# A change to a kernel

A Trainium2 kernel in raw Bass. Each change is traced through the code before it is run; then its result is given, and at the end why.

## The kernel

This version passes the check below. Parts that the changes do not touch are left out, as marked.

~~~python
from contextlib import ExitStack
import concourse.bass as bass
from concourse import mybir
ALU = mybir.AluOpType
ACT = mybir.ActivationFunctionType
F32 = mybir.dt.float32
BF16 = mybir.dt.bfloat16
AX_X = mybir.AxisListType.X
P = 128
B, S, D = 64, 64, 128
TILES = B * S // P
H, DH = 16, 64
INNER = H * DH
HALF_HEADS = H // 2
CH = INNER // P
E0, TOP0 = 64, 4
E1, I1 = 32, 64
GROUPS1, GSIZE1 = 4, 8
ROUTED_SCALING = 2.5
LN_EPS = 1e-5
MASK1 = -1e10
GATE, UP, DOWN, SHARED, SHARED_DOWN, ROUTER1, ROUTER0 = 0, 16, 32, 48, 50, 51, 52
BQ, BK, BV = 53, 54, 55
BLOCKS = 56
MASKED = -1e30
REGION = B * S + P
SLOTS0 = 192
BATCH = 4
BATCHES = SLOTS0 // BATCH
BANK = 512
SLOTS = 4
def head(hh):
    return 2 * (hh % HALF_HEADS) + hh // HALF_HEADS
class Steps:
    def __init__(self, sem, names, first=-1):
        self.sem, self.names, self.first = sem, names, first
    def at(self, name, it):
        return (it - self.first) * len(self.names) + self.names.index(name) + 1
    def wait(self, eng, name, it):
# ... lines 40 to 45 stand in the diff
        eng.sem_inc(self.sem, 1)
class Mem:
    def __init__(self, nc, ctx):
        self.nc, self.ctx = nc, ctx
    def sb(self, name, shape, dt=F32):
        return self.ctx.enter_context(self.nc.sbuf_tensor(name, shape, dt))
    def psum(self, name, shape, dt=F32):
        return self.ctx.enter_context(self.nc.psum_tensor(name, shape, dt))
    def sem(self, name):
        return self.ctx.enter_context(self.nc.semaphore(name))
def run_tiles(eng_loop, body, n=TILES, apart=1):
    body(-1, False, True)
    with eng_loop.Fori(0, n - apart) as it:
        body(it, True, True)
    for it in range(n - apart, n):
        body(it, True, it + 1 < n)
def setup(nc, m, w):
    g = {}
    g["x"] = m.sb("x_sb", [P, TILES, D])
    g["ctx"] = m.sb("ctx_sb", [P, TILES, D])
    g["ident"] = m.sb("ident", [P, P])
    g["neg_half"] = m.sb("neg_half", [P, 2])
    g["batch_sel"] = m.sb("batch_sel", [P, P], BF16)
    g["mask0"] = m.sb("mask0", [P, TILES, P], BF16)
    g["eps"] = m.sb("eps", [P, 2])
    g["tri"] = m.sb("tri", [P, GROUPS1, GROUPS1])
    g["before"] = m.sb("before", [P, P], BF16)
    g["ones"] = m.sb("ones", [P, P], BF16)
    g["zeros"] = m.sb("zeros", [P, D])
    g["expert_id"] = m.sb("expert_id", [P, E0])
    g["slot_id"] = m.sb("slot_id", [P, 2])
    g["starts"] = m.sb("starts", [P, TILES])
    g["base"] = m.sb("base", [P, E0])
    g["chosen"] = m.sb("chosen", [P, TILES, TOP0])
    g["position"] = m.sb("position", [P, TILES, TOP0])
    g["gates"] = m.sb("gates", [P, TILES, TOP0])
    g["first_row"] = m.sb("first_row", [P, E0])
    ids = m.sb("ids", [P, E0 + 2 + TILES], mybir.dt.int32)
    g["xs"] = nc.dram_tensor("expert_tokens", (E0 * REGION, D), F32).ap()
    g["ys"] = nc.dram_tensor("expert_outputs", (SLOTS0 * P, D), F32).ap()
    s_ids = m.sem("ids_made")
    g["tanh_g"] = m.sb("tanh_g", [P, 4])
    g["cols"] = m.sb("cols", [P, 4])
    g["wq0"] = m.sb("wq0", [P, INNER])
    g["wkv0"] = m.sb("wkv0", [P, 2 * INNER])
    g["wout0"] = m.sb("wout0", [P, CH, D])
    g["gain_o"] = m.sb("gain_o", [P, D])
    g["bias_o"] = m.sb("bias_o", [P, D])
    ident_one = m.sb("ident_one", [P, P])
    sel_low = m.sb("sel_low", [P, P])
    mask_raw = m.sb("mask_raw", [2, TILES, S], mybir.dt.uint8)
# ... lines 97 to 191 left out
def attention0(nc, m0, g):
    with ExitStack() as ctx:
# ... lines 194 to 213 left out
        PE = Steps(m.sem("a_pe"), ["s0", "s1", "s2", "s3", "x", "k0", "k1", "k2", "k3", "q0", "q1",
                                   "pt0", "pt1", "pt2", "pt3", "pv0", "pv1", "v0", "v1", "v2", "v3",
                                   "ot0", "ot1", "y"])
        SC = Steps(m.sem("a_act"), ["exp0", "exp1", "x", "exp2", "k0", "exp3", "k1", "k2", "k3", "q0", "q1",
                                    "pt0", "pt1", "pt2", "pt3", "ot0", "ot1"])
        VE = Steps(m.sem("a_dve"), ["stats", "go1", "aggr", "norm", "max0", "sub0", "max1", "sub1", "max2", "sub2",
                                    "max3", "sub3", "sum0", "sum1", "sum2", "sum3", "recip", "pv0", "pv1",
                                    "v0", "v1", "v2", "v3", "ystats", "go2", "yaggr", "ynorm"])
        PO = Steps(m.sem("a_pool"), ["r1", "r2", "r3", "r4", "r5", "r6", "r7", "y1", "y2", "g1", "g2", "x1"])
# ... lines 223 to 229 left out
        with nc.Block() as block:
            @block.tensor
            def _(pe):
# ... lines 233 to 236 left out
                def body(it, cur, nxt):
                    for q in range(4):
                        if not cur:
                            PE.skip(pe, f"s{q}", it)
                            continue
                        if q == 0:
                            SC.wait(pe, "q1", it - 1)
# ... lines 244 to 255 left out
                    def do(names, run, emit):
                        for n in names:
                            free(n, it)
                            if not run:
                                PE.skip(pe, n, it)
# ... lines 261 to 267 left out
                    def proj_k(n):
                        if n == "k0":
# ... lines 270 to 318 left out
                    do(["k0", "k1", "k2", "k3"], nxt, proj_k)
                    do(["q0", "q1"], nxt, proj_q)
                    do(["pt0", "pt1", "pt2", "pt3"], cur, t_probs)
                    do(["pv0", "pv1"], cur, pv)
                    do(["v0", "v1", "v2", "v3"], nxt, proj_v)
# ... lines 324 to 327 left out
            def _(act):
                def body(it, cur, nxt):
                    for n in SC.names:
                        runs = nxt if n[0] in "xkq" else cur
                        if not runs:
                            SC.skip(act, n, it)
# ... lines 334 to 367 left out
            def _(dve):
                def body(it, cur, nxt):
                    if nxt:
# ... lines 371 to 374 left out
                        dve.sem_inc(VE.sem, 1)
# ... lines 376 to 384 left out
                    else:
                        for n in ("stats", "go1", "aggr", "norm"):
                            VE.skip(dve, n, it)
                    if cur:
                        for q in range(4):
                            s4 = scores[:, q, :].rearrange("p (h j) -> p h j", h=4)
                            PE.wait(dve, f"s{q}", it)
                            if q == 0:
                                VE.wait(dve, "pv1", it - 1)
# ... lines 394 to 414 left out
                    else:
                        for n in VE.names[4:19]:
                            VE.skip(dve, n, it)
                    for n in ("v0", "v1", "v2", "v3"):
                        if not nxt:
                            VE.skip(dve, n, it)
# ... lines 421 to 424 left out
                    if cur:
# ... lines 426 to 429 left out
                        dve.sem_inc(VE.sem, 1)
# ... lines 431 to 436 left out
                    else:
                        for n in ("ystats", "go2", "yaggr", "ynorm"):
                            VE.skip(dve, n, it)
                run_tiles(nc.vector, body)
            @block.gpsimd
            def _(pool):
                def body(it, cur, nxt):
# ... lines 444 to 447 left out
                    if nxt:
                        VE.wait(pool, "aggr", it)
                        VE.wait(pool, "norm", it - 1)
                        chain("r1", pool.tensor_tensor(tmp[:, 0:2], mv[:, 0:2, 1], g["eps"][:, :], ALU.add))
                        chain("r2", pool.tensor_tensor(rstd[:, 0:2], tmp[:, 0:2], nh[:, :], ALU.pow))
# ... lines 453 to 457 left out
                    else:
                        for n in PO.names[:7]:
                            PO.skip(pool, n, it)
# ... lines 461 to 469 left out
                    else:
                        for n in PO.names[7:]:
                            PO.skip(pool, n, it)
# ... lines 473 to 519 left out
                    last = pe.matmul(bias_bank[:, 0:D], g["wT"][:, BV, k:k + 1].broadcast_to([P, P]),
                                     g["wo1"][:, k, :], start=(k == 0), stop=(k == CH - 1))
                last.then_inc(biased, 1)
            @block.scalar
            def _(act):
                for n, blocks in enumerate(sets):
                    act.wait_ge(turned, n + 1)
                    if blocks[-1] < ROUTER1:
                        last = act.activation(g["wT"][:, blocks[0]:blocks[-1] + 1, :].rearrange("p k c -> p (k c)"),
                                              banks[:, n % 4, 0:len(blocks) * P], ACT.Copy)
                    else:
                        for j, k in enumerate(blocks):
                            last = act.activation(g["wT"][:, k, 0:rows[k]], banks[:, n % 4, j * P:j * P + rows[k]],
                                                  ACT.Copy, scale=DH ** -0.5 if k == BQ else 1.0)
                    last.then_inc(kept, 1)
            @block.vector
            def _(dve):
                dve.wait_ge(g["loads1"], g["n_late"])
                dve.tensor_scalar(g["mask1"][:, :], g["mask1"][:, :], -1.0, 1.0, ALU.mult,
                                  ALU.add).then_inc(mask_step, 1)
                dve.wait_ge(mask_step, 1)
                dve.tensor_scalar(g["mask1"][:, :], g["mask1"][:, :], MASK1, None, ALU.mult)
                dve.wait_ge(biased, 1)
                dve.tensor_tensor(g["out_bias1"][:, :], bias_bank[:, 0:D], g["out_bias1"][:, :],
                                  ALU.add).then_inc(mask_step, 1)
                dve.wait_ge(mask_step, 2)
                dve.tensor_scalar(g["out_bias1"][:, :], g["out_bias1"][:, :], g["tanh_g"][:, 1:2], None,
                                  ALU.mult).then_inc(mask_step, 1)
class Route:
    def __init__(self, nc, m, g, bank):
        self.nc, self.g, self.bank = nc, g, bank
        self.xf = m.sb("r_xf", [P, D])
        self.xfT = m.sb("r_xfT", [P, P])
        self.stats = m.sb("r_stats", [P, 6])
        self.mv = m.sb("r_mv", [P, 2])
        self.tmp = m.sb("r_tmp", [P, 1])
        self.rstd = m.sb("r_rstd", [P, 1])
        self.th = m.sb("r_th", [P, E0])
        self.sc = m.sb("r_scores", [P, E0])
        self.top8 = m.sb("r_top8", [P, 8])
        self.index8 = m.sb("r_index8", [P, 8], mybir.dt.uint32)
        self.onehot = m.sb("r_onehot", [P, TOP0, E0])
        self.sent = m.sb("r_sent", [P, E0], BF16)
        self.pos = m.sb("r_pos", [P, E0])
        self.at = m.sb("r_at", [P, TOP0, E0])
        self.rows = m.sb("r_rows", [P, TOP0], mybir.dt.uint32)
        self.scattered = m.sem("scattered")
        self.PE = Steps(m.sem("r_pe"), ["x", "logits", "rank"])
# ... lines 568 to 574 stand in the diff
            self.VE.wait(pe, "norm", it)
            pe.transpose(self.bank[:, 0:P], self.xf[:, :], g["ident"][:, :]).then_inc(PE.sem, 1)
        elif part == 1:
            self.SC.wait(pe, "x", it)
            pe.matmul(self.bank[:, P:P + E0], self.xfT[:, :], g["wT"][:, ROUTER0, 0:E0], start=True,
                      stop=True).then_inc(PE.sem, 1)
        else:
            self.VE.wait(pe, "sent", it)
            self.SC.wait(pe, "logits", it)
            pe.matmul(self.bank[:, P + E0:P + 2 * E0], g["before"][:, :], self.sent[:, :], start=True, stop=True)
            pe.matmul(self.bank[:, P + 2 * E0:P + 3 * E0], g["ones"][:, :], self.sent[:, :], start=True,
                      stop=True).then_inc(PE.sem, 1)
    def on_scalar(self, act, it):
        self.PE.wait(act, "x", it)
        act.activation(self.xfT[:, :], self.bank[:, 0:P], ACT.Copy).then_inc(self.SC.sem, 1)
        self.PE.wait(act, "logits", it)
        self.VE.wait(act, "sc", it - 1)
        act.activation(self.th[:, :], self.bank[:, P:P + E0], ACT.Tanh, scale=0.5).then_inc(self.SC.sem, 1)
    def on_vector(self, dve, it, part):
        g, VE = self.g, self.VE
        xt = g["x"][:, it, :]
        def chain(name, ins):
            ins.then_inc(VE.sem, 1)
            VE.wait(dve, name, it)
        def seen():
            dve.sem_inc(VE.sem, 1)
        if part == 0:
            chain("stats", dve.bn_stats(self.stats[:, :], xt))
            self.PO.wait(dve, "r2", it - 1)
            seen()
            dve.bn_aggr(self.mv[:, :], self.stats[:, :]).then_inc(VE.sem, 1)
        elif part == 1:
            VE.wait(dve, "aggr", it)
            self.PO.wait(dve, "r2", it)
            self.PE.wait(dve, "x", it - 1)
            if not (isinstance(it, int) and it == 0):
                dve.wait_ge(self.scattered, 16 * TOP0 * it)
            dve.tensor_scalar(self.xf[:, :], xt, self.mv[:, 0:1], self.rstd[:, :], ALU.subtract,
                              ALU.mult).then_inc(VE.sem, 1)
        elif part == 2:
            self.SC.wait(dve, "logits", it)
            chain("sc", dve.tensor_scalar(self.sc[:, :], self.th[:, :], 0.5, 0.5, ALU.mult, ALU.add))
            seen()
            chain("top", dve.max(self.top8[:, :], self.sc[:, :]))
            seen()
            dve.max_index(self.index8[:, :], self.top8[:, :], self.sc[:, :]).then_inc(VE.sem, 1)
            dve.tensor_scalar(g["gates"][:, it, :], self.top8[:, 0:TOP0], g["tanh_g"][:, 2:3], None, ALU.mult)
            VE.wait(dve, "index", it)
            chain("chosen", dve.tensor_copy(g["chosen"][:, it, :], self.index8[:, 0:TOP0]))
            ids = g["expert_id"][:, :].unsqueeze(1).broadcast_to([P, TOP0, E0])
            chain("onehot", dve.tensor_tensor(
                self.onehot[:, :, :], ids, g["chosen"][:, it, :].unsqueeze(2).broadcast_to([P, TOP0, E0]),
                ALU.is_equal))
            with self.nc.allow_low_precision("zeros and ones"):
                dve.tensor_reduce(self.sent[:, :], self.onehot[:, :, :].rearrange("p j e -> p e j"), AX_X,
                                  ALU.add).then_inc(VE.sem, 1)
        else:
            self.PE.wait(dve, "rank", it)
            chain("pos", dve.tensor_tensor(self.pos[:, :], self.bank[:, P + E0:P + 2 * E0], g["base"][:, :],
                                           ALU.add))
            dve.tensor_tensor(g["base"][:, :], self.bank[:, P + 2 * E0:P + 3 * E0], g["base"][:, :],
                              ALU.add).then_inc(VE.sem, 1)
            chain("at", dve.tensor_tensor(self.at[:, :, :], self.onehot[:, :, :],
                                          self.pos[:, :].unsqueeze(1).broadcast_to([P, TOP0, E0]), ALU.mult))
            chain("position", dve.tensor_reduce(g["position"][:, it, :], self.at[:, :, :], AX_X, ALU.add))
            dve.scalar_tensor_tensor(self.rows[:, :], g["chosen"][:, it, :], float(REGION),
                                     g["position"][:, it, :], ALU.mult, ALU.add).then_inc(VE.sem, 1)
    def on_gpsimd(self, pool, it, part):
        g, PO = self.g, self.PO
        if part == 0:
            self.VE.wait(pool, "aggr", it)
            pool.tensor_tensor(self.tmp[:, :], self.mv[:, 1:2], g["eps"][:, 0:1], ALU.add).then_inc(PO.sem, 1)
            PO.wait(pool, "r1", it)
            self.VE.wait(pool, "norm", it - 1)
# ... lines 649 to 654 stand in the diff
def route_alone(nc, m0, g):
    with ExitStack() as ctx:
        m = Mem(nc, ctx)
        bank = m.psum("r_bank", [P, BANK])
        route = Route(nc, m, g, bank)
        for s in (route.PE, route.SC, route.VE, route.PO):
            s.first = 0
        with nc.Block() as block:
            def loop(eng, body):
                body(0)
                with eng.Fori(1, TILES) as it:
                    body(it)
            @block.tensor
            def _(pe):
                def body(it):
                    if not isinstance(it, int) or it > 0:
                        route.VE.wait(pe, "base", it - 1)
                    for part in range(3):
                        route.on_tensor(pe, it, part)
                loop(nc.tensor, body)
            @block.scalar
            def _(act):
                loop(nc.scalar, lambda it: route.on_scalar(act, it))
            @block.vector
            def _(dve):
                def body(it):
                    for part in range(4):
                        route.on_vector(dve, it, part)
                loop(nc.vector, body)
            @block.gpsimd
            def _(pool):
                def body(it):
                    for part in range(2):
                        route.on_gpsimd(pool, it, part)
                loop(nc.gpsimd, body)
                pool.wait_ge(route.scattered, 16 * TOP0 * TILES)
def experts0(nc, m0, g, w):
    with ExitStack() as ctx:
        m = Mem(nc, ctx)
        keys = m.sb("b_keys", [P, E0, P])
        values = m.sb("b_values", [P, E0, D])
        table = m.sb("b_table", [1, 512], mybir.dt.int32)
        counts = m.sb("b_counts", [1, E0], mybir.dt.int32)
        weights_in = m.sem("b_weights_in")
        tails_sp, tails_act = m.sem("b_tails_sp"), m.sem("b_tails_act")
        with ExitStack() as ctx2:
            n = Mem(nc, ctx2)
            over = n.sb("b_over", [P, E0, TILES])
# ... lines 703 to 781 left out
        PE = Steps(m.sem("b_pe"), ["y", "ht", "h", "x"], 0)
        SC = Steps(m.sem("b_act"), ["ht", "x"], 0)
        VE = Steps(m.sem("b_dve"), ["y", "h"], 0)
# ... lines 785 to 787 left out
        def over_time(eng, body):
            for n in range(4):
                body(n, n, 0)
            with eng.Fori(4, BATCHES, 4) as n4:
# ... lines 792 to 795 left out
        with nc.Block() as block:
# ... lines 797 to 824 left out
            def _(pe):
# ... lines 826 to 828 left out
                def body(n, u, n4):
                    for name in PE.names:
                        if not active(name, n):
                            PE.skip(pe, name, n)
# ... lines 833 to 858 left out
            def _(act):
                def body(n, u, n4):
                    for name, bank, dst in (("ht", t_bank, hT), ("x", x_bank, xT)):
                        if not active(name, n):
                            SC.skip(act, name, n)
                            continue
                        PE.wait(act, name, n)
                        act.activation(dst[:, :, :].rearrange("p j c -> p (j c)"), bank[:, :],
                                       ACT.Copy).then_inc(SC.sem, 1)
                over_time(nc.scalar, body)
            @block.vector
            def _(dve):
                def body(n, u, n4):
                    if active("y", n):
                        PE.wait(dve, "y", n)
                        if not isinstance(n, int) or n >= 7:
                            dve.wait_ge(stored[(u + 1) % 4], n4 * 4 if u == 3 else (n4 - 4) * 4)
                        dve.tensor_copy(y[:, (u + 1) % 4, :, :].rearrange("p j c -> p (j c)"),
                                        y_bank[:, :]).then_inc(VE.sem, 1)
                    else:
                        VE.skip(dve, "y", n)
                    if active("h", n):
                        PE.wait(dve, "h", n)
                        dve.tensor_scalar(h[:, :, :].rearrange("p j c -> p (j c)"), h_bank[:, :], 0.0, None,
                                          ALU.max).then_inc(VE.sem, 1)
                    else:
                        VE.skip(dve, "h", n)
                over_time(nc.vector, body)
def attention1(nc, m0, g):
    with ExitStack() as ctx:
        m = Mem(nc, ctx)
        inT = m.sb("c_inT", [P, 2, P])
        kT = m.sb("c_kT", [P, CH, P])
        qT = m.sb("c_qT", [P, CH, P])
        v = m.sb("c_v", [P, 2, BANK])
        probs = m.sb("c_probs", [P, CH, 2, S])
        probsT = m.sb("c_probsT", [P, CH, P])
        o = m.sb("c_o", [P, INNER])
        oT = m.sb("c_oT", [P, CH, P])
        rows = m.sb("c_rows", [P, 2, D])
        stats = m.sb("c_stats", [P, 6])
        mv = m.sb("c_mv", [P, 2])
        tmp = m.sb("c_tmp", [P, 1])
        rstd = m.sb("c_rstd", [P, 1])
        mx = m.sb("c_mx", [P, H])
        sums = m.sb("c_sums", [P, H])
        rsum = m.sb("c_rsum", [P, H])
        scores = m.psum("c_scores", [P, 2, BANK])
# ... lines 907 to 913 stand in the diff
                                    "k0", "k1", "q0", "q1", "sum0", "sum1", "recip", "pv0", "pv1", "y1", "y2"])
# ... lines 915 to 920 stand in the diff
        fetched = m.sb("c_fetched", [P, TOP0, D])
        RING = ["k0", "k1", "q0", "q1", "pt0", "pt1", "pv0", "pv1", "v0", "v1", "ot0", "ot1"]
        assert len(RING) % SLOTS == 0
        evac = {n: (VE if n[0] in "kq" or n[:2] == "pv" else SC) for n in RING}
        def slot(n):
            return ring[:, RING.index(n) % SLOTS, :]
        with nc.Block() as block:
            @block.tensor
            def _(pe):
                def body(it, cur, nxt):
                    def free(n):
                        i = RING.index(n) - SLOTS
                        evac[RING[i]].wait(pe, RING[i], it if i >= 0 else it - 1)
                    def do(names, run, emit):
                        for n in names:
# ... lines 936 to 941 stand in the diff
                    def score(n):
                        h2 = int(n[1])
                        r = DH * h2
# ... lines 945 to 950 stand in the diff
                                                 qT[r:r + DH, c, S * b:S * b + S],
                                                 kT[r:r + DH, c, S * b:S * b + S], start=True, stop=True)
                        return last
                    def t_in(n):
                        VE.wait(pe, "norm", it)
                        PO.wait(pe, "copy", it)
                        SC.wait(pe, "x", it - 1)
                        for j in range(2):
                            last = pe.transpose(in_bank[:, j * P:j * P + P], rows[:, j, :], g["ident"][:, :])
                        return last
                    def proj(n):
                        if n == "k0":
                            SC.wait(pe, "x", it)
                        wt, src = (g["wk1"], 1) if n[0] == "k" else (g["wq1"], 0)
                        for j in range(4):
                            c = 4 * int(n[1]) + j
                            last = pe.matmul(slot(n)[:, j * P:j * P + P],
                                             wt[:, 2 * c:2 * c + 2, :].rearrange("p h e -> p (h e)"),
                                             inT[:, src, :], start=True, stop=True)
                        return last
                    def proj_v(n):
                        b = int(n[1])
                        for h2 in range(2):
                            last = pe.matmul(slot(n)[S * h2:S * h2 + S, :], inT[:, 1, S * b:S * b + S],
                                             g["wv1"][:, 8 * h2:8 * h2 + 8, :].rearrange("p h e -> p (h e)"),
                                             start=True, stop=True)
                        return last
                    def t_probs(n):
                        if n == "pt0":
                            SC.wait(pe, "exp1", it)
                        for j in range(4):
                            last = pe.transpose(slot(n)[:, j * P:j * P + P], probs[:, 4 * int(n[2]) + j, :, :].rearrange("p a j -> p (a j)"),
                                                g["ident"][:, :])
                        return last
                    def pv(n):
# ... lines 986 to 991 stand in the diff
                                last = pe.matmul(slot(n)[S * b:S * b + S, c * DH:c * DH + DH],
                                                 probsT[r:r + S, c, S * b:S * b + S],
                                                 v[r:r + S, b, c * DH:c * DH + DH], start=True, stop=True)
                        return last
                    def t_o(n):
                        VE.wait(pe, f"pv{n[2]}", it)
                        for j in range(4):
                            k = 4 * int(n[2]) + j
                            last = pe.transpose(slot(n)[:, j * P:j * P + P], o[:, k * P:k * P + P],
                                                g["ident"][:, :])
                        return last
                    def out(n):
                        SC.wait(pe, "ot1", it)
                        VE.wait(pe, "y1", it - 1)
                        for k in range(CH):
                            last = pe.matmul(y_bank[:, 0:D], oT[:, k, :], g["wo1"][:, k, :],
                                             start=(k == 0), stop=(k == CH - 1))
                        return last
                    do(["s0", "s1"], cur, score)
                    do(["x"], nxt, t_in)
                    do(["k0", "k1", "q0", "q1"], nxt, proj)
                    do(["pt0", "pt1"], cur, t_probs)
                    do(["pv0", "pv1"], cur, pv)
                    do(["v0", "v1"], nxt, proj_v)
                    do(["ot0", "ot1"], cur, t_o)
                    do(["y"], cur, out)
                run_tiles(nc.tensor, body)
            @block.scalar
            def _(act):
                def body(it, cur, nxt):
                    for n in SC.names:
                        if not (nxt if n[0] in "xv" else cur):
                            SC.skip(act, n, it)
                            continue
                        if n[:3] == "exp":
                            VE.wait(act, f"sub{n[3]}", it)
                            p = probs[:, :, int(n[3]), :]
                            act.activation(p, p, ACT.Exp).then_inc(SC.sem, 1)
                            continue
                        PE.wait(act, n, it)
                        if n == "x":
                            src, dst = in_bank[:, 0:2 * P], inT[:, :, :].rearrange("p a b -> p (a b)")
                        elif n[0] == "v":
                            src, dst = slot(n), v[:, int(n[1]), :]
                        else:
                            c = 4 * int(n[2])
                            to = probsT if n[:2] == "pt" else oT
                            src, dst = slot(n), to[:, c:c + 4, :].rearrange("p c j -> p (c j)")
# ... lines 1040 to 1042 left out
            def _(dve):
                def body(it, cur, nxt):
                    def skip(names):
                        for n in names:
                            VE.skip(dve, n, it)
                    combine(it, nxt)
                    locate(it, nxt and not (isinstance(it, int) and it + 2 >= TILES))
                    if nxt:
                        dve.bn_stats(stats[:, :], g["x"][:, it + 1, :]).then_inc(VE.sem, 1)
                        VE.wait(dve, "stats", it)
                        PO.wait(dve, "r2", it - 1)
                        dve.sem_inc(VE.sem, 1)
                        dve.bn_aggr(mv[:, :], stats[:, :]).then_inc(VE.sem, 1)
                        VE.wait(dve, "aggr", it)
                        PO.wait(dve, "r2", it)
# ... lines 1058 to 1060 left out
                    else:
                        skip(["stats", "go", "aggr", "norm"])
                    if cur:
                        for h2 in range(2):
                            s8 = scores[:, h2, :].rearrange("p (c j) -> p c j", j=S)
                            p8 = probs[:, :, h2, :]
                            m8 = mx[:, 8 * h2:8 * h2 + 8]
                            PE.wait(dve, f"s{h2}", it)
                            PE.wait(dve, "pt1", it - 1)
                            dve.tensor_tensor(p8, s8, g["mask1"][:, :].unsqueeze(1).broadcast_to([P, CH, S]),
                                              ALU.add).then_inc(VE.sem, 1)
                            VE.wait(dve, f"add{h2}", it)
                            dve.tensor_reduce(m8, p8, AX_X, ALU.max).then_inc(VE.sem, 1)
                            VE.wait(dve, f"max{h2}", it)
                            dve.tensor_tensor(p8, p8, m8.unsqueeze(2).broadcast_to([P, CH, S]),
                                              ALU.subtract).then_inc(VE.sem, 1)
                    else:
                        skip(VE.names[4:10])
                    for n in ("k0", "k1", "q0", "q1"):
                        if not nxt:
                            skip([n])
# ... lines 1082 to 1088 left out
                    if cur:
                        for h2 in range(2):
                            SC.wait(dve, f"exp{h2}", it)
                            dve.tensor_reduce(sums[:, 8 * h2:8 * h2 + 8], probs[:, :, h2, :], AX_X,
# ... lines 1093 to 1098 left out
                            PE.wait(dve, f"ot{j}", it - 1)
                            dve.tensor_tensor(
                                o[:, j * BANK:j * BANK + BANK].rearrange("p (h e) -> p h e", e=DH),
                                slot(f"pv{j}").rearrange("p (h e) -> p h e", e=DH),
                                rsum[:, 8 * j:8 * j + 8].unsqueeze(2).broadcast_to([P, 8, DH]),
                                ALU.mult).then_inc(VE.sem, 1)
                        PE.wait(dve, "y", it)
                        xt = g["x"][:, it, :]
                        dve.scalar_tensor_tensor(xt, y_bank[:, 0:D], g["tanh_g"][:, 1:2], xt, ALU.mult,
                                                 ALU.add).then_inc(VE.sem, 1)
                        VE.wait(dve, "y1", it)
                        dve.tensor_tensor(xt, xt, g["out_bias1"][:, :], ALU.add).then_inc(VE.sem, 1)
                    else:
                        skip(VE.names[14:])
                def combine(it, run):
                    if not run:
                        for n in GV.names[:4]:
                            GV.skip(dve, n, it)
                        return
                    xt = g["x"][:, it + 1, :]
                    dve.wait_ge(gathered, (it + 2) * 16 * TOP0)
                    for j in range(TOP0):
                        dve.scalar_tensor_tensor(xt, fetched[:, j, :], g["gates"][:, it + 1, j:j + 1], xt, ALU.mult,
                                                 ALU.add).then_inc(GV.sem, 1)
                        GV.wait(dve, f"sum{j}", it)
                def locate(it, run):
                    if not run:
                        for n in GV.names[4:]:
                            GV.skip(dve, n, it)
                        return
                    shape = [P, TOP0, E0]
                    dve.tensor_tensor(onehot[:, :, :], g["expert_id"][:, :].unsqueeze(1).broadcast_to(shape),
                                      g["chosen"][:, it + 2, :].unsqueeze(2).broadcast_to(shape),
                                      ALU.is_equal).then_inc(GV.sem, 1)
                    GV.wait(dve, "onehot", it)
                    dve.tensor_tensor(onehot[:, :, :], onehot[:, :, :],
                                      g["first_row"][:, :].unsqueeze(1).broadcast_to(shape),
                                      ALU.mult).then_inc(GV.sem, 1)
                    GV.wait(dve, "row", it)
                    dve.tensor_reduce(first[:, :], onehot[:, :, :], AX_X, ALU.add).then_inc(GV.sem, 1)
                    GV.wait(dve, "first", it)
                    dve.tensor_tensor(rows_u[:, :], first[:, :], g["position"][:, it + 2, :],
                                      ALU.add).then_inc(GV.sem, 1)
                combine(-2, False)
                locate(-2, True)
                run_tiles(nc.vector, body, apart=2)
            @block.gpsimd
# ... lines 1146 to 1151 stand in the diff
                                                bounds_check=SLOTS0 * P - 1).then_inc(gathered, 16)
                gather(-2)
                def body(it, cur, nxt):
                    if nxt and not (isinstance(it, int) and it + 2 >= TILES):
                        gather(it)
                    if not nxt:
                        for n in PO.names:
                            PO.skip(pool, n, it)
                        return
                    PE.wait(pool, "x", it - 1)
                    pool.tensor_copy(rows[:, 1, :], g["ctx"][:, it + 1, :]).then_inc(PO.sem, 1)
                    VE.wait(pool, "aggr", it)
                    VE.wait(pool, "norm", it - 1)
                    pool.tensor_tensor(tmp[:, :], mv[:, 1:2], g["eps"][:, 0:1], ALU.add).then_inc(PO.sem, 1)
                    PO.wait(pool, "r1", it)
                    pool.tensor_tensor(rstd[:, :], tmp[:, :], g["neg_half"][:, 0:1], ALU.pow).then_inc(PO.sem, 1)
                run_tiles(nc.gpsimd, body, apart=2)
def experts1(nc, m0, g, out):
    with ExitStack() as ctx:
        m = Mem(nc, ctx)
        xfT = m.sb("d_xfT", [P, P])
        xf = m.sb("d_xf", [P, D])
        stats = m.sb("d_stats", [P, 6])
        mv = m.sb("d_mv", [P, 2])
        tmp = m.sb("d_tmp", [P, 1])
        rstd = m.sb("d_rstd", [P, 1])
        th_l = m.sb("d_th_l", [P, E1])
        sc = m.sb("d_scores", [P, E1])
        choice = m.sb("d_choice", [P, E1])
        top = m.sb("d_top", [P, GROUPS1, 8])
        gs = m.sb("d_group_scores", [P, GROUPS1])
        gt = m.sb("d_gt", [P, GROUPS1, GROUPS1])
        eq = m.sb("d_eq", [P, GROUPS1, GROUPS1])
        rank = m.sb("d_rank", [P, GROUPS1])
        gm = m.sb("d_group_mask", [P, GROUPS1])
        masked = m.sb("d_masked", [P, E1])
        top8 = m.sb("d_top8", [P, 8])
        left = m.sb("d_left", [P, E1])
        picked = m.sb("d_picked", [P, E1])
        wsum = m.sb("d_wsum", [P, 4])
        wts = m.sb("d_wts", [P, E1])
        th = m.sb("d_th", [P, 2, BANK])
        a = m.sb("d_a", [P, 2, BANK])
        h = m.sb("d_h", [P, 2, BANK])
        hT = m.sb("d_hT", [P, 2, BANK])
        g_bank = m.psum("d_g_bank", [P, 2, BANK])
        u_bank = m.psum("d_u_bank", [P, 2, BANK])
# ... lines 1199 to 1204 left out
        PE = Steps(m.sem("d_pe"), ["gu0", "gu1", "t0", "gu2", "t1", "y0", "gu3", "t2", "y1", "gu4", "x", "t3", "y2",
                                   "t4", "y3", "logits", "y4"])
        SC = Steps(m.sem("d_act"), ["th0", "th1", "t0", "th2", "t1", "th3", "t2", "th4", "x", "t3", "t4", "logits"])
# ... lines 1208 to 1210 left out
        VE = Steps(m.sem("d_dve"), ["a0", "b0", "a1", "b1", "a2", "b2", "stats", "go", "aggr", "norm",
                                    "a3", "b3", "a4", "b4", "y"] + ROUTE)
        PO = Steps(m.sem("d_pool"), ["c0", "c1", "c2", "r1", "r2", "c3"])
        with nc.Block() as block:
            @block.tensor
            def _(pe):
                def body(it, cur, nxt):
# ... lines 1218 to 1251 left out
                    for n in PE.names:
                        if not (nxt if n in ("x", "logits") else cur):
                            PE.skip(pe, n, it)
# ... lines 1255 to 1267 left out
            def _(act):
                def body(it, cur, nxt):
                    for n in SC.names:
                        if not (nxt if n in ("x", "logits") else cur):
                            SC.skip(act, n, it)
# ... lines 1273 to 1295 left out
            def _(dve):
                def body(it, cur, nxt):
                    def act_out(q):
                        if not cur:
                            VE.skip(dve, f"a{q}", it)
                            VE.skip(dve, f"b{q}", it)
# ... lines 1302 to 1321 left out
                    if nxt:
                        dve.bn_stats(stats[:, :], g["x"][:, it + 1, :]).then_inc(VE.sem, 1)
                        VE.wait(dve, "stats", it)
                        PO.wait(dve, "r2", it - 1)
                        dve.sem_inc(VE.sem, 1)
                        dve.bn_aggr(mv[:, :], stats[:, :]).then_inc(VE.sem, 1)
                        VE.wait(dve, "aggr", it)
                        PO.wait(dve, "r2", it)
# ... lines 1330 to 1332 left out
                    else:
                        for n in ("stats", "go", "aggr", "norm"):
                            VE.skip(dve, n, it)
# ... lines 1336 to 1342 left out
                    else:
                        VE.skip(dve, "y", it)
                    if not nxt:
                        for n in ROUTE:
                            VE.skip(dve, n, it)
# ... lines 1348 to 1353 left out
                    def seen(name):
                        dve.sem_inc(VE.sem, 1)
# ... lines 1356 to 1387 left out
            def _(pool):
                def body(it, cur, nxt):
                    def weigh(q):
                        if not cur:
                            PO.skip(pool, f"c{q}", it)
# ... lines 1393 to 1406 left out
                    if nxt:
                        VE.wait(pool, "aggr", it)
                        pool.tensor_tensor(tmp[:, :], mv[:, 1:2], g["eps"][:, 0:1], ALU.add).then_inc(PO.sem, 1)
                        PO.wait(pool, "r1", it)
                        VE.wait(pool, "norm", it - 1)
                        pool.tensor_tensor(rstd[:, :], tmp[:, :], g["neg_half"][:, 0:1], ALU.pow).then_inc(PO.sem, 1)
                    else:
                        PO.skip(pool, "r1", it)
                        PO.skip(pool, "r2", it)
                    weigh(3)
                run_tiles(nc.gpsimd, body)
            @block.sync
            def _(sp):
                out_v = out.rearrange("(t b) s d -> t (b s) d", b=2)
                with nc.sync.Fori(0, TILES) as it:
                    VE.wait(sp, "y", it)
                    sp.dma_start(out_v[it], g["x"][:, it, :]).then_inc(stored, 16)
                sp.wait_ge(stored, 16 * TILES)
STAGES = 15
def flamingo(nc, w, out):
    with ExitStack() as ctx:
        m = Mem(nc, ctx)
        g = setup(nc, m, w)
        finish_weights(nc, m, g, w)
        if STAGES & 1:
            attention0(nc, m, g)
        if STAGES & 2:
            route_alone(nc, m, g)
            experts0(nc, m, g, w)
        if STAGES & 4:
            attention1(nc, m, g)
        if STAGES & 8:
            experts1(nc, m, g, out)
        else:
            write_out(nc, m, g, out)
def write_out(nc, m, g, out):
    stored = m.sem("stored")
    with nc.Block() as block:
        @block.sync
        def _(sp):
            sp.dma_start(out.rearrange("(t b) s d -> (b s) t d", b=2), g["x"][:, :, :]).then_inc(stored, 16)
            sp.wait_ge(stored, 16)
_OUTS = [((B, S, D), 'float32')]
def kernel(**inputs):
    import numpy as _np
    import concourse.bacc as _bacc
    from concourse.bass_utils import run_bass_kernel_spmd as _run
    nc = _bacc.Bacc("TRN2", target_bir_lowering=False, num_devices=1)
# ... lines 1455 to 1462 stand in the diff
    out = nc.dram_tensor("out_0_dram", shape, mybir.dt.from_np(_np.dtype(dtype)), kind="ExternalOutput").ap()
    flamingo(nc, w, out)
    r = _run(nc, [arrays], core_ids=[0])
    return r.results[0]["out_0_dram"]
~~~

## The check

Each version is built for the chip and then run in the instruction-level simulator with its race detector on. The run must end, and the outputs must be finite and agree with the reference within bounds. A version can fail by a data race, a semaphore race, a deadlock, NaN or inf, wrong values, a read of memory that it has not written, or a refusal by the build. The simulator fills memory that was never written with NaN and refuses most reads of bytes that still belong to an earlier tile.

## Change 1, to the kernel above

~~~diff
--- before.py
+++ after.py
@@ -40,6 +40,8 @@
         if isinstance(it, int) and it < self.first:
             return
         eng.wait_ge(self.sem, self.at(name, it))
+    def count(self, eng):
+        eng.sem_inc(self.sem, 1)
     def skip(self, eng, name, it):
         if self.at(name, it) > 1:
             eng.wait_ge(self.sem, self.at(name, it) - 1)
@@ -568,7 +570,7 @@
         self.SC = Steps(m.sem("r_act"), ["x", "logits"])
         self.VE = Steps(m.sem("r_dve"), ["stats", "go", "aggr", "norm", "sc", "go_top", "top", "go_index", "index",
                                          "chosen", "onehot", "sent", "pos", "base", "at", "position", "rows"])
-        self.PO = Steps(m.sem("r_pool"), ["r1", "r2"])
+        self.PO = Steps(m.sem("r_pool"), ["r1", "r2", "go"])
     def on_tensor(self, pe, it, part):
         g, PE = self.g, self.PE
         if part == 0:
@@ -649,6 +651,7 @@
             pool.tensor_tensor(self.rstd[:, :], self.tmp[:, :], g["neg_half"][:, 0:1], ALU.pow).then_inc(PO.sem, 1)
         else:
             self.VE.wait(pool, "rows", it)
+            PO.count(pool)
             for j in range(TOP0):
                 pool.indirect_dma_start(g["xs"], bass.IndirectOffsetOnAxis(self.rows[:, j:j + 1], 0), self.xf[:, :],
                                         None, bounds_check=E0 * REGION - 1).then_inc(self.scattered, 16)
@@ -907,7 +910,8 @@
         in_bank = m.psum("c_in_bank", [P, BANK])
         y_bank = m.psum("c_y_bank", [P, BANK])
         ring = m.psum("c_ring", [P, SLOTS, BANK])
-        PE = Steps(m.sem("c_pe"), ["s0", "s1", "x", "k0", "k1", "q0", "q1", "pt0", "pt1", "pv0", "pv1",
+        PE = Steps(m.sem("c_pe"), ["go_s0", "s0", "go_s1", "s1", "x", "k0", "k1", "q0", "q1", "pt0", "pt1",
+                                   "go_pv0", "pv0", "go_pv1", "pv1",
                                    "v0", "v1", "ot0", "ot1", "y"])
         SC = Steps(m.sem("c_act"), ["exp0", "x", "exp1", "pt0", "pt1", "v0", "v1", "ot0", "ot1"])
         VE = Steps(m.sem("c_dve"), ["stats", "go", "aggr", "norm", "add0", "max0", "sub0", "add1", "max1", "sub1",
@@ -915,6 +919,7 @@
         PO = Steps(m.sem("c_pool"), ["copy", "r1", "r2"])
         GV = Steps(m.sem("c_gather_dve"), ["sum0", "sum1", "sum2", "sum3", "onehot", "row", "first", "rows"], -2)
         gathered = m.sem("c_gathered")
+        rows_seen = m.sem("c_rows_seen")
         onehot = m.sb("c_onehot", [P, TOP0, E0])
         first = m.sb("c_first", [P, TOP0])
         rows_u = m.sb("c_out_rows", [P, TOP0], mybir.dt.uint32)
@@ -936,6 +941,8 @@
                             if n in RING:
                                 free(n)
                             if not run:
+                                if "go_" + n in PE.names:
+                                    PE.skip(pe, "go_" + n, it)
                                 PE.skip(pe, n, it)
                                 continue
                             emit(n).then_inc(PE.sem, 1)
@@ -945,6 +952,7 @@
                         if h2 == 0:
                             VE.wait(pe, "q1", it - 1)
                         VE.wait(pe, f"add{h2}", it - 1)
+                        PE.count(pe)
                         for c in range(CH):
                             for b in range(2):
                                 last = pe.matmul(scores[S * b:S * b + S, h2, c * S:c * S + S],
@@ -986,6 +994,7 @@
                         if n == "pv0":
                             SC.wait(pe, "pt1", it)
                             SC.wait(pe, "v1", it - 1)
+                        PE.count(pe)
                         r = S * int(n[2])
                         for c in range(CH):
                             for b in range(2):
@@ -1146,6 +1155,7 @@
             def _(pool):
                 def gather(it):
                     GV.wait(pool, "rows", it)
+                    pool.sem_inc(rows_seen, 1)
                     for j in range(TOP0):
                         pool.indirect_dma_start(fetched[:, j, :], None, g["ys"],
                                                 bass.IndirectOffsetOnAxis(rows_u[:, j:j + 1], 0),
@@ -1455,8 +1465,6 @@
     arrays, w = {}, {}
     for name, value in inputs.items():
         a = _np.ascontiguousarray(value)
-        if a.dtype == _np.bool_:
-            a = a.view(_np.uint8)
         arrays[f"in_{name}_dram"] = a
         w[name] = nc.dram_tensor(f"in_{name}_dram", a.shape, mybir.dt.from_np(a.dtype), kind="ExternalInput").ap()
     shape, dtype = _OUTS[0]
~~~

### Trace

1. The diff in order.
   - `Steps.count` is new: a bare `eng.sem_inc(self.sem, 1)`.
   - `Route.PO` gets a third step, `"go"`.
   - `on_gpsimd` part 1 calls `PO.count(pool)` before the scatters.
   - `attention1`'s `PE` gets `go_s0`, `go_s1`, `go_pv0`, `go_pv1`, going from 16 names to 20.
   - A new semaphore, `rows_seen`.
   - `do` skips the `go_` step before a skipped step.
   - `score` and `pv` call `PE.count(pe)` after their waits and before their matmuls (banks `scores[:, h2]` and the ring slots).
   - `gather` increments `rows_seen`.
   - `kernel` no longer views bool inputs as uint8.

2. `count` against its neighbour `skip`. `skip` first does `eng.wait_ge(self.sem, self.at(name, it) - 1)` and only then increments. `count` has no such wait. The existing bare `dve.sem_inc` calls in `Route.on_vector` and in `attention1` each follow a `VE.wait` on the preceding step (`chain("stats", ...)`, `chain("sc", ...)`, `chain("top", ...)`, `VE.wait(dve, "stats", it)`). So each use of `count` needs some other wait showing that the preceding step of the same semaphore has completed.

3. `Route.PO`, three steps per tile with `first = 0`. For tile 0: r1 = 1, r2 = 2, go = 3; for tile 1: 4, 5, 6; for tile 31: 94, 95, 96. Can `go` fire before r2 completes? Before it, pool runs `self.VE.wait(pool, "rows", it)`. The `rows` step comes after `norm` on the vector queue, and `norm` is issued after `self.PO.wait(dve, "r2", it)`. So r2 of the same tile has completed when `go` is added.

4. The other side of that step: can r1 of tile it+1 come before `go` of tile it? Pool issues r1 after `self.VE.wait(pool, "aggr", it)`, later on the same queue than `go`, and the sequencer performs `go` before it dispatches r1. The vector waits for r2 use `at`, which now multiplies by 3, so tile 0's r2 is 2 and tile 1's is 5. Each value belongs to one increment. This hunk closes.

5. Numbering of `attention1`'s `PE`, with `first = -1` and 20 names: go_s0 1, s0 2, go_s1 3, s1 4, x 5, k0 6, k1 7, q0 8, q1 9, pt0 10, pt1 11, go_pv0 12, pv0 13, go_pv1 14, pv1 15, v0 16, v1 17, ot0 18, ot1 19, y 20. Trip -1 has `cur` False, so `do` skips go_s0 then s0, go_s1 then s1: values 1 to 4, each after a wait for the one before. x to q1 are real. The pt and pv steps are skipped in order, with the go_ steps in place. v0 and v1 are real, then ot0, ot1 and y are skipped. The trip ends at exactly 20, and y's skip has waited for 19. The `do` order matches the name order, so the totals agree on every trip, the last one (it = 31, `nxt` False) included.

6. Trip 0, `score("s0")`. The waits are `VE.wait(pe, "q1", -1)` and `VE.wait(pe, "add0", -1)`. Then `count` raises `PE.sem` from 20 to 21, and 16 matmuls go to `scores[:, 0, :]`, the last with `.then_inc(PE.sem, 1)`, meant to make 22. At this point nothing earlier is in flight on the semaphore, so go_s0 of trip 0 is sound.

7. Trip 0, `score("s1")`. With `h2 == 1` the q1 wait is not run. The only wait is `VE.wait(pe, f"add{h2}", it - 1)`, which is add1 of trip -1, posted by `skip(VE.names[4:10])` on the vector engine. "s1" is not in `RING`, so `free` does not run. Does anything here wait for s0 of trip 0? No printed line does. `count` is therefore reached as soon as the s0 matmuls are dispatched.

8. When does a bare increment on the tensor queue fire? The Trainium skill's PSUM page states that semaphore operations and nops run on the sequencer, which waits only for earlier instructions to be dispatched, and that an increment there is not a completion signal. The in-order completion of matmuls does not help, since go_s1 is not a matmul.

9. Consequence in numbers. After go_s0 the value is 21. If go_s1 fires while the s0 matmuls are running, the value becomes 22. The vector engine's `PE.wait(dve, "s0", 0)` is `wait_ge` of 20 + 2 = 22. So this wait can be met by go_s1 instead of by the s0 matmul. The vector then runs `dve.tensor_tensor(p8, s8, ...)` on `scores[:, 0, :]`, the bank TensorE is still writing. Could `PE.wait(dve, "pt1", -1)` hold it back? Its value is 11, already passed. The race stands.

10. Middle trip, it = 10: go_s0 is 221 and y of trip 9 is 220. Does go_s0 wait for y of trip 9? Its waits are q1 and add0 of trip 9, both earlier in the vector order than `pv0`, so they say nothing about ot or y. go_s0 may come while y is in flight and supply the 220 that `PE.wait(dve, "y", 9)` needs. This is a second instance, met from trip 1 on.

11. `pv`. For pv0 the line `SC.wait(pe, "pt1", it)` implies that PE's pt1 is done, since the scalar copy waits on it, so go_pv0 is ordered. For pv1, `free("pv1")` takes ring index 7 - 4 = 3, which is q1 on `VE`, and the pv0 conditions are not repeated. Nothing waits for pv0. go_pv1 (value 14 within a trip) can stand in for pv0 (13) while pv0's matmuls run. This is a third instance of the fault.

12. `rows_seen` is incremented after `GV.wait(pool, "rows", it)`, is used by one engine and is waited on by none. It has a separate semaphore, so it alters no other count.

13. The wrapper hunk. Whether an input is bool is not printed; `mask_raw` is uint8 and its load is in omitted lines. What `from_np` does with bool is unknown builder behaviour. A refusal is possible but cannot be derived here.

14. Weighing. The numbering is consistent, so no deadlock appears, and the `Route` hunk is ordered through `norm`. What fails is the unguarded `count` on TensorE: go_s1 of trip 0 is not ordered after s0's completion, and the wait for 22 can be met by either increment. The overlapping read of the PSUM bank follows from that wait being satisfied early, so the semaphore is the first fault. The forecast is a semaphore race, with the bool hunk as a lesser possibility of a refusal at build time.

Verdict before the run: it fails with a semaphore race (chance of passing: 12 in 100).

### Result

The version failed with a semaphore race.

~~~text
SemaphoreRace: DVE (I-4833) waits for semaphore $138 c_pe >= 22, which can be met by PE (I-4199) (incremented it to 10), PE (I-4202) (incremented it to 11), PE (I-4205) (incremented it to 12), PE (I-4207) (incremented it to 13), PE (I-4210) (incremented it to 14), PE (I-4212) (incremented it to 15), PE (I-4215) (incremented it to 16), PE (I-4218) (incremented it to 17), PE (I-4221) (incremented it to 18), PE (I-4224) (incremented it to 19), PE (I-4226) (incremented it to 20), PE (I-4240) (incremented it to 21), PE (I-4256) (incremented it to 22) and also by PE (I-4199) (incremented it to 10), PE (I-4202) (incremented it to 11), PE (I-4205) (incremented it to 12), PE (I-4207) (incremented it to 13), PE (I-4210) (incremented it to 14), PE (I-4212) (incremented it to 15), PE (I-4215) (incremented it to 16), PE (I-4218) (incremented it to 17), PE (I-4221) (incremented it to 18), PE (I-4224) 
~~~

## Trying a fix

Steps 7 to 9 found this: the DVE wait on `c_pe` for 22 is s0 of trip 0, and `count` can stand in for it; the message is cut. Steps 10 and 11 name its twins. `count` must first wait for the preceding step, which mends every call at once.

~~~diff
--- before.py
+++ after.py
@@ -41,5 +41,6 @@
             return
         eng.wait_ge(self.sem, self.at(name, it))
-    def count(self, eng):
+    def count(self, eng, name, it):
+        eng.wait_ge(self.sem, self.at(name, it) - 1)
         eng.sem_inc(self.sem, 1)
     def skip(self, eng, name, it):
@@ -652,5 +653,5 @@
         else:
             self.VE.wait(pool, "rows", it)
-            PO.count(pool)
+            PO.count(pool, "go", it)
             for j in range(TOP0):
                 pool.indirect_dma_start(g["xs"], bass.IndirectOffsetOnAxis(self.rows[:, j:j + 1], 0), self.xf[:, :],
@@ -953,5 +954,5 @@
                             VE.wait(pe, "q1", it - 1)
                         VE.wait(pe, f"add{h2}", it - 1)
-                        PE.count(pe)
+                        PE.count(pe, "go_" + n, it)
                         for c in range(CH):
                             for b in range(2):
@@ -995,5 +996,5 @@
                             SC.wait(pe, "pt1", it)
                             SC.wait(pe, "v1", it - 1)
-                        PE.count(pe)
+                        PE.count(pe, "go_" + n, it)
                         r = S * int(n[2])
                         for c in range(CH):
~~~

Before go_s1 of trip 0 the tensor queue now waits for 22, so that increment follows s0's matmuls; go_s0 waits for the last trip's y and go_pv1 for pv0. Each awaited step is earlier on the same queue, so no cycle arises, and the totals stay 20 and 3 per trip. The new waits take loop expressions of a kind already in use. A second fault hidden behind the first, perhaps from the bool hunk, is the remaining risk. Chance of passing: 88 in 100.

The patched version passed the check.

The pass confirms that guarding `count` ends the race with the hunks of `rows_seen` and the bool view in place; it was not run on a chip. The fault is cured. What is given up is overlap on the tensor queue: s1's matmuls wait for s0's to complete, pv1's for pv0's, and s0's for the preceding y. The new waits for r2 and pt1 only repeat order found in steps 3 and 11.

## Why change 1 failed

The deciding rule is in the Trainium skill's PSUM page: a sequencer increment waits only for the dispatch of earlier work, so by itself, with no wait or drain before it that covers that work, it signals no completion. Where every increment is 1, as on `c_pe`, an increment that a wait did not count is safe only when it is ordered after that wait or after the increments that the wait counted.

Before the change these lines were protected because each real step on `c_pe` was counted by a matmul or transpose, which complete in program order, and `skip` waited for the step before it.

A chip could be harmed: by that page's rules VectorE could read `scores[:, 0, :]` while TensorE writes the bank, giving stale data or a collision (not run).

The trace in hindsight. Steps 7 to 9 decided it and hold.

The further fault of step 10 (`go_s0` standing in for y) holds by the printed lines. That of step 11 (`go_pv1` for pv0) holds for the missing order, but no wait on `c_pe` for pv0 is printed, so the wait that it would meet early rests on left-out lines, which the trace did not say. Neither was run alone; the patched version closes both with the same wait.

The pass also settles the doubt in step 13 for the check, as the bool hunk stays in. Step 13 rested on left-out lines and said so. Steps 3 and 4 on `PO.sem` hold by the printed lines, but the passing run does not test the bare increment there, since the patched version puts a wait before it.

To carry over. When a bare `sem_inc` is added to a semaphore that engine instructions also count, check for each wait that does not count it that it is ordered after the increments which that wait counted, or after the wait itself, because the sequencer can raise the count before the earlier work on its queue completes.
